# Multi-head cross-attention with output projection, residual and layer normalisation

A Trainium2 kernel in raw Bass, and a series of changes to it. Each change is traced through the code, then its result is given.

The kernel handles 16 batches in unrolled steps, each engine running its own program and meeting the others through counted semaphores. The tensor engine projects keys, values and queries from operands split into high and low parts, which the scalar and vector engines produce, and GpSimd forms the low halves of the values and of the probabilities. A full step takes row maxima through the two `ps_d` banks, scores through `ps_s`, weighted values through `ps_acc`, and query projections and the output through `ps_x`. Buffers needed only during setup and the first steps are allocated on the `early` stack, and later buffers such as `result` and `p32` reuse that memory. `S.wait` turns a step number into a semaphore count with `(a * self.first + c) // by`.

## The inputs

The reference program's inputs, by name, type and shape:

~~~text
x: float32 [16, 256, 256]
ctx_1024: float32 [16, 77, 256]
L0_xattn_W_qkv: float32 [768, 256]
L0_xattn_b_qkv: float32 [768]
L0_xattn_W_o: float32 [256, 256]
L0_xattn_b_o: float32 [256]
L0_xattn_ln_gamma: float32 [256]
L0_xattn_ln_beta: float32 [256]
~~~

## The kernel

This version passes the check below. Parts that the changes do not touch are left out, as marked.

~~~python
import math
from contextlib import ExitStack
import concourse.bass as bass
from concourse import mybir
F32 = mybir.dt.float32
F32R = mybir.dt.float32r
BF16 = mybir.dt.bfloat16
FP16 = mybir.dt.float16
U32 = mybir.dt.uint32
ALU = mybir.AluOpType
ACT = mybir.ActivationFunctionType
AX = mybir.AxisListType
B, SQ, D, SKV, H = 16, 256, 256, 77, 16
DK = D // H
P = 128
HALVES = 2
HH = H // HALVES
KC = D // P
QT = SQ // P
PAIR = 2 * SQ
PACKED = HH * SKV
TILES = -(-PACKED // P)
WIDE = TILES * P
UNITS = HALVES * TILES // 2
DMAX_HEADS = HH // 2
DMAX = QT * HALVES * 2
VW = DK + 1
VP = 2
V_TOP = 2.0 ** 14
V_TINY = 2.0 ** -100
GROUP = 4
GROUPS = B // GROUP
GK = GROUP * SKV
KSLOTS = 4
PSLOTS = 4
P32SLOTS = 2
MROWS = 32
WARM_PASSES = 18
LOW_TILES = 3
MIX_LOW = SKV * HH // 2 // P * P
MIX_HIGH = -(-SKV * HH // 2 // P) * P
MAX_ROWS = HALVES * HH
V_SPLIT = GROUP
V_PARTS = ((0, V_SPLIT), (V_SPLIT, B))
VROW = HALVES * VP * VW
BO_LOW = 32
LN_EPS = 1e-5
SCALE = 1.0 / math.sqrt(DK)
EXP_SHIFT = 10 * math.log(2.0)
LAST_STEP = B + 2
def segments():
    out = []
    for t in range(TILES):
        for h in range(HH):
            a, b = max(P * t, SKV * h), min(P * (t + 1), SKV * (h + 1))
            if a < b:
                out.append((t, h, a - P * t, a - SKV * h, b - a, len(out)))
    return out
SEGMENTS = segments()
NSEG = len(SEGMENTS)
# ... lines 61 to 72 left out
    def lin(self, a, c, by=1):
        return (a * self.first + c) // by
    def wait(self, eng, sem, a, c, by=1):
        if self.lin(a, c, by) > 0:
            eng.wait_ge(sem, self.lin(a, c, by))
    def batch(self, tensor, back, axis):
        return tensor[self.first - back] if axis == 0 else tensor[:, self.first - back]
def all_steps(emit):
    for s in range(LAST_STEP + 1):
        emit(Step(s))
def cross_attention_kernel(nc, xT, x, cT, wqT, wkT, wvT, woT, bias_cols, bias_rows, ident,
                           minus_low, minus_high, out):
    ctx = ExitStack()
    with ctx:
        def sb(name, shape, dt, stack=ctx):
            return stack.enter_context(nc.sbuf_tensor(name, shape, dt))
        def sem(name):
            return ctx.enter_context(nc.semaphore(name))
        wq_h, wq_l = sb("wq_h", [P, KC, D], F32R), sb("wq_l", [P, KC, D], F32R)
        wo_h, wo_l = sb("wo_h", [P, KC, D], F32R), sb("wo_l", [P, KC, D], F32R)
        kT = sb("kT", [P, B, HALVES, 2, SKV], F32R)
        kblk = sb("kblk", [P, KSLOTS, HALVES, 2, WIDE], F32R)
        vblk_all = sb("vblk", [P, B * HALVES * NSEG * VP * VW], FP16)
        vblk = [vblk_all[:, b0 * NSEG * VROW:b1 * NSEG * VROW]
                .rearrange("p (n b f v w) -> p n b f v w", n=NSEG, f=HALVES, v=VP, w=VW) for b0, b1 in V_PARTS]
        xT_raw = sb("xT_raw", [P, KC, PAIR], F32)
        xT_h, xT_l = sb("xT_h", [P, KC, PAIR], F32R), sb("xT_l", [P, KC, PAIR], F32R)
        q_low = [sb(f"q_low{n}", [P, HALVES, PAIR], F32R) for n in range(2)]
        q_high = [sb(f"q_high{n}", [P, HALVES, PAIR], F32R) for n in range(2)]
        q_lo = [sb(f"q_lo{n}", [P, HALVES, PAIR], F32R) for n in range(2)]
        warm_rows = sb("warm_rows", [P, SQ], BF16)
        c_max, w_max = sb("c_max", [P, GROUPS, KC], F32), sb("w_max", [P, KC], F32)
        v_scale, v_unscale = sb("v_scale", [P, GROUPS], F32), sb("v_unscale", [P, GROUPS], F32)
        ident_sb = sb("ident_sb", [P, P], F32)
        cols_sb = sb("cols_sb", [P, 3 * HALVES], F32)
        bq_sb, bk_sb, bv_sb = (cols_sb[:, HALVES * n:HALVES * (n + 1)] for n in range(3))
        rows_sb = sb("rows_sb", [P, 3 * D], F32)
        bo_sb, gamma_sb, beta_sb = (rows_sb[:, D * n:D * (n + 1)] for n in range(3))
        maxima = sb("maxima", [P, QT, MROWS], F32)
        bq_low, low_mask = sb("bq_low", [P, HALVES], F32), sb("low_mask", [P, 1], F32)
        shift, warm = sb("shift", [P, 1], F32), sb("warm", [P, 1], F32)
        recip = sb("recip", [P, HALVES, QT, HH], F32)
        bo_parts, pick = sb("bo_parts", [P, D], F32R), sb("pick", [P, P], F32R)
# ... lines 116 to 119 left out
        early = ExitStack()
        vparts_all = sb("vparts", [SKV, B * HH * VROW], FP16, early)
        vparts = [vparts_all[:, b0 * HH * VROW:b1 * HH * VROW]
                  .rearrange("p (h b f v w) -> p h b f v w", h=HH, f=HALVES, v=VP, w=VW) for b0, b1 in V_PARTS]
# ... lines 124 to 127 left out
        c_h, c_l = sb("c_h", [P, 2, KC, GK], F32R, early), sb("c_l", [P, 2, KC, GK], F32R, early)
        vwhole = sb("vwhole", [SKV, 2, 2, D], F32, early)
        early.close()
        q_mix = [sb("q_mix0", [P, HALVES, 2, PAIR], F32R)]
        result = sb("result", [P, 2, QT, D], F32)
        sb("under_vparts", [P, B * H * VP * VW // 2 - HALVES * 2 * PAIR - 2 * QT * D], F32)
        p32 = sb("p32", [P, P32SLOTS, 2, SQ], F32)
        p_h, p_l = sb("p_h", [P, PSLOTS, 2, SQ], FP16), sb("p_l", [P, PSLOTS, 2, SQ], FP16)
        ctx_n = sb("ctx_n", [P, QT, D], F32)
        ctx_h, ctx_l = sb("ctx_h", [P, HALVES, SQ], F32R), sb("ctx_l", [P, HALVES, SQ], F32R)
        x_rows = sb("x_rows", [P, 2, QT, D], F32)
        q_mix.append(sb("q_mix1", [P, HALVES, 2, PAIR], F32R))
        y = sb("y", [P, QT, D], F32)
        def bank(name, shape):
            return ctx.enter_context(nc.psum_tensor(name, shape, F32))
        ps_s = [bank(f"ps_s{n}", [P, 2, SQ]) for n in range(2)]
        ps_acc = [bank(f"ps_acc{n}", [P, 512]) for n in range(2)]
        ps_d = [bank(f"ps_d{n}", [P, 512]) for n in range(2)]
        ps_x = [bank(f"ps_x{n}", [P, 512]) for n in range(2)]
        ld_w = [sem(f"ld_w{n}") for n in range(4)]
# ... lines 148 to 159 left out
        cleared_k = [sem(f"cleared_k{n}") for n in range(2)]
        mask_ones, mask_set, bq_low_set = sem("mask_ones"), sem("mask_set"), sem("bq_low_set")
        cleared_v, cleared_parts, cleared_m = sem("cleared_v"), sem("cleared_parts"), sem("cleared_m")
        minus_set, minus_copied, shift_set = sem("minus_set"), sem("minus_copied"), sem("shift_set")
        w_hi, w_lo = sem("w_hi"), sem("w_lo")
        c_hi, c_lo = sem("c_hi"), sem("c_lo")
        bo_done = sem("bo_done")
        bo_hi, bo_split = sem("bo_hi"), sem("bo_split")
        pick_cleared, pick_set = sem("pick_cleared"), sem("pick_set")
        pe_bo, pe_k, pe_v = sem("pe_bo"), sem("pe_k"), sem("pe_v")
        k_hi, k_lo = sem("k_hi"), sem("k_lo")
        v_hi, v_lo = sem("v_hi"), sem("v_lo")
        warm_set = sem("warm_set")
        w_max_done, c_max_done, pe_bound = sem("w_max_done"), sem("c_max_done"), sem("pe_bound")
        unscale_set, scale_set = sem("unscale_set"), sem("scale_set")
        x_hi, x_lo = sem("x_hi"), sem("x_lo")
        pe_q, q_hi, q_lo_done = sem("pe_q"), sem("q_hi"), sem("q_lo_done")
        pe_d, max_done, pe_m, m_done = sem("pe_d"), sem("max_done"), sem("pe_m"), sem("m_done")
        pe_s, exp16, rest16 = sem("pe_s"), sem("exp16"), sem("rest16")
        pe_e, rec_done, norm_done = sem("pe_e"), sem("rec_done"), sem("norm_done")
        pe_t, ctx_hi, ctx_lo = sem("pe_t"), sem("ctx_hi"), sem("ctx_lo")
        pe_o, y_done = sem("pe_o"), sem("y_done")
        stats_done, var_done = sem("stats_done"), sem("var_done")
        half_set, eps_added, root_done = sem("half_set"), sem("eps_added"), sem("root_done")
        centred, scaled, result_done, finished = sem("centred"), sem("scaled"), sem("result_done"), sem("finished")
# ... lines 185 to 189 left out
        WK, WV, WQ, WO = range(4)
        split_w = {WK: (wk_h, wk_l), WV: (wv_h, wv_l), WQ: (wq_h, wq_l), WO: (wo_h, wo_l)}
        V_TASKS = B // 2
        def value_view(v, part):
            group = int(2 * v >= V_SPLIT)
            b = 2 * v - V_PARTS[group][0]
            return vparts[group][:, :, b:b + 2, :, part, 0:DK].rearrange("p h b f w -> p (b f) h w")
        def merged(t):
            return (t + 1) * P <= MIX_LOW or t * P >= MIX_HIGH
        def context_turned(s, f):
            return (ps_d[0], 0) if s == B and f else (ps_x[0], f * SQ)
        low_rows, high_rows = slice(P - MROWS, P), slice(0, MROWS)
        low_cols, high_cols = LOW_TILES * P, PACKED - LOW_TILES * P
# ... lines 203 to 207 left out
        def _(sp):
            def load_weight(n, w):
                sp.dma_start(w_raw[:, n], w.rearrange("(k p) n -> p k n", p=P)).then_inc(ld_w[n], 16)
            def load_k(batch, slot):
                for h in range(HH):
                    rows = slice(DK * h, DK * (h + 1))
                    sp.dma_start(
                        kblk[rows, 2 * slot:2 * slot + 2, :, :, SKV * h:SKV * (h + 1)].rearrange("p b f l k -> p (b f l) k").bitcast(F32),
                        kT[rows, bass.ds(batch, 2)].rearrange("p b f l k -> p (b f l) k").bitcast(F32)).then_inc(ld_k[slot], 16)
            def load_twins(slot):
                for to, rows, c0, c1 in ((slice(P // 2, P), slice(0, P // 2), 0, MIX_LOW),
                                         (slice(0, P // 2), slice(P // 2, P), MIX_HIGH, PACKED)):
                    sp.dma_start(kblk[to, 2 * slot:2 * slot + 2, :, 1, c0:c1].rearrange("p s f c -> p (s f) c").bitcast(F32),
                                 kblk[rows, 2 * slot:2 * slot + 2, :, 0, c0:c1]
                                 .rearrange("p s f c -> p (s f) c").bitcast(F32)).then_inc(ld_twin[slot], 16)
            def load_mix(slot):
                low, high = slice(0, P // 2), slice(P // 2, P)
                for part, to, source, rows in ((0, low, q_low, low), (0, high, q_lo, low),
                                               (1, low, q_lo, high), (1, high, q_high, high)):
                    sp.dma_start(q_mix[slot][to, :, part].bitcast(F32), source[slot][rows].bitcast(F32)).then_inc(ld_mix[slot], 16)
            def load_zero(slot):
                zeros = kblk[DK:2 * DK, :, :, 0, 2 * SKV:2 * SKV + P].rearrange("p s f c -> p (s f) c")
                sp.dma_start(q_high[slot][0:MAX_ROWS].rearrange("p f (n c) -> p (f n) c", c=P).bitcast(F32),
                             zeros.bitcast(F32)).then_inc(ld_zero[slot], 16)
            def move_minus(slot):
                for rows, c0, c1 in ((low_rows, 0, MIX_LOW), (high_rows, MIX_HIGH, PACKED)):
                    sp.dma_start(kblk[rows, 2 * slot:2 * slot + 2, :, 0, c0:c1].rearrange("p s f c -> p (s f) c").bitcast(F32),
                                 kblk[rows, 2 * slot:2 * slot + 2, :, 1, c0:c1]
                                 .rearrange("p s f c -> p (s f) c").bitcast(F32)).then_inc(minus_moved, 16)
            def load_v(part):
                b0, b1 = V_PARTS[part]
                sp.wait_ge(cleared_v, (1, 4)[part])
                for done in (v_hi, v_lo):
                    sp.wait_ge(done, b1 // 2)
                for t, h, row, key, n, seg in SEGMENTS:
                    sp.dma_start(vblk[part][row:row + n, seg].rearrange("p b f v w -> p (b f v w)"),
                                 vparts[part][key:key + n, h].rearrange("p b f v w -> p (b f v w)")).then_inc(ld_v[part], 16)
# ... lines 245 to 267 left out
            def step(S):
                s = S.first
                if S.load_x:
                    S.wait(sp, x_lo, 1, 4, by=2)
                    sp.dma_start(xT_raw[:], xT_v[:, :, bass.ds(S.lin(SQ, 4 * SQ), PAIR)]).then_inc(ld_xT, 16)
                if S.load_k:
                    if s == 2:
# ... lines 275 to 279 left out
                if S.scores:
                    if s == 0:
                        sp.wait_ge(pe_v, V_TASKS)
                        sp.wait_ge(pe_bo, 1)
                    S.wait(sp, y_done, 1, -1)
# ... lines 285 to 311 left out
        def _(pe):
            def mm(o, w, m, start, stop):
                return nc.tensor.matmul(o, w, m, start=start, stop=stop, skip_group_check=True)
            def three(o, w, m):
                for k in range(KC):
                    ins = chunk(o, w, m, k, k == 0)
                return ins
            def chunk(o, w, m, k, start):
                for a, b in ((0, 0), (0, 1), (1, 0)):
                    ins = mm(o, w(a, k), m(b, k), start and (a, b) == (0, 0), k == KC - 1 and (a, b) == (1, 0))
                return ins
            def project_k(g):
                if g:
                    pe.wait_ge(c_lo, g + 1)
                for f in range(HALVES):
                    if g == 0 and f == 0:
                        for i, (a, b) in enumerate(((0, 0), (1, 0), (0, 1))):
                            if i == 0:
                                pe.wait_ge(w_hi, 1)
                                pe.wait_ge(c_hi, 1)
                            elif i == 1:
                                pe.wait_ge(w_lo, 1)
                            else:
                                pe.wait_ge(c_lo, 1)
                            for k in range(KC):
                                ins = mm(ps_x[0][:, 0:GK], (wk_h, wk_l)[a][:, k, 0:P], (c_h, c_l)[b][:, 0, k, :],
                                         (i, k) == (0, 0), (i, k) == (2, KC - 1))
                        ins.then_inc(pe_k, 1)
                        continue
                    if g == 2:
                        pe.wait_ge(q_lo_done, f + 1)
                    elif g:
                        pe.wait_ge(k_lo, HALVES * (g - 1) + f + 1)
                    three(ps_x[f][:, 0:GK], lambda a, k: (wk_h, wk_l)[a][:, k, f * P:(f + 1) * P],
                          lambda b, k: (c_h, c_l)[b][:, g % 2, k, :]).then_inc(pe_k, 1)
            def bound_v(g):
                pe.wait_ge(w_max_done, 1)
                pe.wait_ge(c_max_done, g + 1)
                for k in range(KC):
                    ins = mm(ps_s[0][:, 0, g:g + 1], w_max[:, k:k + 1].to_broadcast([P, P]), c_max[:, g, k:k + 1],
                             k == 0, k == KC - 1)
                ins.then_inc(pe_bound, 1)
            def project_v(g, n):
                if n == 0:
                    bound_v(g)
                if g:
                    pe.wait_ge(v_hi, 2 * g + n - 1)
                for j in range(2):
                    at = (2 * n + j) * SKV
                    ins = three(ps_acc[n][0:SKV, j * D:(j + 1) * D],
                                lambda a, k: (c_h, c_l)[a][:, g % 2, k, at:at + SKV],
                                lambda b, k: (wv_h, wv_l)[b][:, k, :])
                ins.then_inc(pe_v, 1)
            def project_q(f):
                three(ps_x[f][:], lambda a, k: (wq_h, wq_l)[a][:, k, f * P:(f + 1) * P],
                      lambda b, k: (xT_h, xT_l)[b][:, k, :]).then_inc(pe_q, 1)
            pe.wait_ge(warm_set, 1)
            for _ in range(WARM_PASSES):
                mm(ps_d[1][:, 0:SQ], warm_rows[:, 0:P], warm_rows[:], True, True)
            project_k(0)
            pe.wait_ge(w_lo, 2)
            project_v(0, 0)
            project_v(0, 1)
            project_k(1)
            project_v(1, 0)
            pe.wait_ge(w_lo, 3)
            pe.wait_ge(x_lo, 1)
            for f in range(HALVES):
                pe.wait_ge(k_lo, HALVES + f + 1)
                project_q(f)
            def step(S, between={}):
                s = S.first
                nb = s + 1
                def max_bank(j):
                    return ps_d[((DMAX + 1) * nb + j) % 2]
                def max_scores(j):
                    n, t, f = j // 4, j // 2 % 2, j % 2
# ... lines 389 to 395 left out
                    else:
                        S.wait(pe, max_done, DMAX, DMAX + j - 1)
                    q0 = nb % 2 * SQ + t * P
                    if j == DMAX // 2 and nb % 2 == 0 and nb >= 4:
                        S.wait(pe, ld_zero[nb // 2 % 2], 16, 16 - 16 * (nb % 4), by=4)
                    mm(max_bank(j)[:, 0:DMAX_HEADS * SKV], (q_low, q_high)[n][nb // 2 % 2][:, f, q0:q0 + P],
                       kblk[:, nb % KSLOTS, f, 0, n * DMAX_HEADS * SKV:(n + 1) * DMAX_HEADS * SKV],
                       True, True).then_inc(pe_d, 1)
                def turn_maxima():
                    S.wait(pe, max_done, DMAX, 2 * DMAX)
                    for t in range(QT):
                        ins = nc.tensor.transpose(max_bank(DMAX)[0:MROWS, t * P:(t + 1) * P], maxima[:, t, :], ident_sb[:])
                    ins.then_inc(pe_m, 1)
                def score_tile(u, n):
# ... lines 410 to 414 left out
                    if u == 0 and n == 0:
                        S.wait(pe, m_done, 1, 1)
                        S.wait(pe, q_lo_done, 1, 2 - s % 2)
                        if s == 0:
                            pe.wait_ge(scale_set, GROUPS)
                            pe.wait_ge(minus_copied, 2 * (KSLOTS - 1) * 16)
                        elif s % 2 == 0 and s >= 4:
                            S.wait(pe, ld_twin[s // 2 % 2], 32, -32 * (s % 4), by=4)
                            S.wait(pe, ld_mix[s // 2 % 2], 16 * 4, -16 * 4 * (s % 4), by=4)
                    tile = slice(t * P, (t + 1) * P)
                    cols = slice(s % 2 * SQ, (s % 2 + 1) * SQ)
                    slot = s // 2 % 2
                    q = (q_low if t < LOW_TILES else q_high)[slot][:, f, cols]
                    o = ps_s[(UNITS * s + u) % 2][:, n, :]
                    mm(o, kblk[:, s % KSLOTS, f, 0, tile], q, True, False)
                    if s >= 4 and merged(t):
                        ins = mm(o, kblk[:, s % KSLOTS, f, 1, tile], q_mix[slot][:, f, t >= LOW_TILES, cols], False, True)
                    else:
                        mm(o, kblk[:, s % KSLOTS, f, 0, tile], q_lo[slot][:, f, cols], False, False)
                        ins = mm(o, kblk[:, s % KSLOTS, f, 1, tile], q, False, True)
                    if n == 1:
                        ins.then_inc(pe_s, 1)
                def weigh(u, n, back):
# ... lines 438 to 440 left out
                    heads = [x[1] for x in SEGMENTS if x[0] == t]
                    s0 = [x[5] for x in SEGMENTS if x[0] == t][0]
                    if n == 0:
                        S.wait(pe, rest16, UNITS, u + 1 - UNITS * back)
                    if t == 0:
                        S.wait(pe, norm_done, HALVES, f + 1 - HALVES * (back + 1))
                    if g == 0:
                        if s == V_SPLIT:
                            pe.wait_ge(ld_v[1], 16 * NSEG)
                        if s == 0:
                            pe.wait_ge(ld_v[0], 16 * NSEG)
                            pe.wait_ge(v_hi, V_TASKS)
                    part = int(s - back >= V_SPLIT)
                    values = vblk[part][:, s0:s0 + len(heads), s - back - V_PARTS[part][0], f]
                    for qt in range(QT):
                        at = (qt * HH + heads[0]) * VW
                        o = ps_acc[f][:, at:at + len(heads) * VW].rearrange("p (n w) -> p n w", w=VW)
                        for j, (p, v) in enumerate(((p_h, 0), (p_h, 1), (p_l, 0))):
                            ins = mm(o, p[:, slot, n, qt * P:(qt + 1) * P],
                                     values[:, :, v, :],
                                     t == 0 and qt == 0 and j == 0, t == TILES - 1 and qt == QT - 1 and j == 2)
                    if n == 1:
                        ins.then_inc(pe_e, 1)
                def turn_context(*halves):
                    S.wait(pe, norm_done, HALVES, halves[-1] - 1)
# ... lines 466 to 475 left out
                def project_out(*halves):
# ... lines 477 to 485 left out
                    for qt in range(QT):
                        if 0 in halves:
                            mm(ps_x[1][:, qt * D:(qt + 1) * D], pick[:], bo_parts[:], qt == 0 or len(halves) == HALVES, False)
                        for k in halves:
                            ins = chunk(ps_x[1][:, qt * D:(qt + 1) * D],
# ... lines 491 to 494 left out
                def next_q(f):
                    if s == 0:
                        pe.wait_ge(k_lo, HALVES * (GROUPS - 1) + f + 1)
                    if f == 0:
                        S.wait(pe, x_lo, 1, 4, by=2)
                        S.wait(pe, ctx_lo, 1, -1)
                    else:
                        S.wait(pe, y_done, 1, -1)
                    project_q(f)
# ... lines 504 to 535 left out
            def project_bias():
                for k in range(KC):
                    ins = mm(ps_s[1][:, 0, :], bv_sb[:, k:k + 1].to_broadcast([P, P]), w_raw[:, WO, k, :], k == 0, k == KC - 1)
                ins.then_inc(pe_bo, 1)
# ... lines 540 to 544 left out
            def bias_and_key():
                project_bias()
                project_k(2)
# ... lines 548 to 553 left out
        def _(act):
            copy, add = ACT.Copy, ACT.Identity
            weights = list(split_w.items())
            def load_context(g):
                act.dma_start(c_raw[:, g % 2], cT_v[:, :, g * GK:(g + 1) * GK]).then_inc(ld_c[g % 2], 16)
# ... lines 559 to 563 left out
            def weight_hi(n):
                w, (hi, _) = weights[n]
                act.wait_ge(ld_w[w], 16)
                nc.scalar.activation(hi[:], w_raw[:, w], copy).then_inc(w_hi, 1)
            def context_hi(g):
                act.wait_ge(ld_c[g % 2], 16 * (g // 2 + 1))
                if g >= 2:
                    act.wait_ge(pe_v, 2 * (g - 1))
                nc.scalar.activation(c_h[:, g % 2], c_raw[:, g % 2], copy).then_inc(c_hi, 1)
            def key_hi(g):
                for f in range(HALVES):
                    act.wait_ge(pe_k, HALVES * g + f + 1)
                    nc.scalar.activation(kT[:, GROUP * g:GROUP * (g + 1), f, 0, :],
                                         ps_x[f][:, 0:GK].rearrange("p (b k) -> p b k", k=SKV), add,
                                         bias=bk_sb[:, f:f + 1]).then_inc(k_hi, 1)
            def value_part(v, part):
                return value_view(v, part)
            def value_hi(v):
                act.wait_ge(pe_v, v + 1)
                act.wait_ge(scale_set, v // 2 + 1)
                if v >= 2:
                    act.wait_ge(v_lo, v - 1)
                nc.scalar.activation(vwhole[:, v % 2].rearrange("p b d -> p (b d)"), ps_acc[v % 2][0:SKV, :],
                                     copy, scale=v_scale[0:SKV, v // 2:v // 2 + 1])
                nc.scalar.activation(value_part(v, 0), ps_acc[v % 2][0:SKV, :].rearrange("p (c h w) -> p c h w", h=HH, w=DK),
                                     copy, scale=v_scale[0:SKV, v // 2:v // 2 + 1]).then_inc(v_hi, 1)
            def query_hi(f, slot):
                nc.scalar.activation(q_low[slot][:, f], ps_x[f][:], add, bias=bq_low[:, f:f + 1], scale=low_mask[:, 0:1])
                nc.scalar.activation(q_high[slot][:, f], ps_x[f][:], add, bias=bq_sb[:, f:f + 1]).then_inc(q_hi, 1)
            def split_x():
                nc.scalar.activation(xT_h[:], xT_raw[:], copy).then_inc(x_hi, 1)
            weight_hi(0)
            context_hi(0)
            weight_hi(1)
            act.wait_ge(ld_cols, 16)
            key_hi(0)
# ... lines 600 to 615 left out
            def step(S):
                s = S.first
                def exponentials(u):
                    S.wait(act, pe_s, UNITS, u + 1)
                    S.wait(act, rest16, UNITS, u + 1 - P32SLOTS)
                    S.wait(act, pe_e, UNITS, u + 1 - PSLOTS)
                    if s == 0 and u == 0:
                        act.wait_ge(pe_bo, 1)
                        act.wait_ge(w_lo, 4)
                    n = UNITS * s + u
                    nc.scalar.activation(p32[:, n % P32SLOTS], ps_s[n % 2][:], ACT.Exp, scale=SCALE)
                    nc.scalar.activation(p_h[:, n % PSLOTS], ps_s[n % 2][:], ACT.Exp, scale=SCALE).then_inc(exp16, 1)
                def context_hi_part(*halves):
                    f, n = halves[0], len(halves)
                    S.wait(act, pe_t, 1, f if s == B else 0)
                    S.wait(act, pe_o, 1, -1)
                    bank, at = context_turned(s, f)
                    nc.scalar.activation(ctx_h[:, f:f + n], bank[:, at:at + n * SQ].rearrange("p (f q) -> p f q", q=SQ),
                                         copy).then_inc(ctx_hi, 1)
                def write_maxima():
                    S.wait(act, pe_m, 1, 2)
                    if s == -1:
                        act.wait_ge(shift_set, 1)
                    nb = s + 1
                    cols = slice(nb % 2 * SQ, (nb % 2 + 1) * SQ)
                    m = ps_d[((DMAX + 1) * nb + DMAX) % 2][0:MROWS, 0:SQ].unsqueeze(1).broadcast_to([MROWS, HALVES, SQ])
                    nc.scalar.activation(q_low[nb // 2 % 2][low_rows, :, cols], m, add, bias=shift[low_rows, 0:1])
                    nc.scalar.activation(q_high[nb // 2 % 2][high_rows, :, cols], m, add,
                                         bias=shift[high_rows, 0:1]).then_inc(m_done, 1)
                for u in range(UNITS):
# ... lines 646 to 655 left out
                    if u == (2 if S.project_q else 1) and S.store and s < LAST_STEP:
                        S.wait(act, root_done, 1, -2)
                        S.wait(act, centred, QT, -2 * QT)
                        for t in range(QT):
                            r = result[:, (s - 3) % 2, t]
                            nc.scalar.activation(r, r, copy, scale=rs_y[:, (s - 3) % 2, t:t + 1]).then_inc(scaled, 1)
                    if s == B and u == 0:
                        context_hi_part(0)
# ... lines 664 to 683 left out
            step(Step(-1))
            value_hi(6)
            value_hi(7)
            all_steps(step)
        @block.vector
        def _(dve):
            weights = list(split_w.items())
            v_ = nc.vector
            def lo(out_, whole, hi):
                return v_.tensor_tensor(out_, whole, hi.bitcast(F32), ALU.subtract)
            def lo_biased(out_, whole, bias, hi):
                return v_.scalar_tensor_tensor(out_, whole, bias, hi.bitcast(F32), ALU.add, ALU.subtract)
            v_.memset(warm_rows[:], 0.0).then_inc(warm_set, 1)
            v_.memset(shift[:], -EXP_SHIFT / SCALE).then_inc(shift_set, 1)
            v_.memset(kblk[:, 0].bitcast(F32), 0.0).then_inc(cleared_k[0], 1)
            v_.memset(maxima[:], 0.0).then_inc(cleared_m, 1)
            v_.memset(low_mask[:], 1.0).then_inc(mask_ones, 1)
            dve.wait_ge(mask_ones, 1)
            v_.memset(low_mask[low_rows], 0.0).then_inc(mask_set, 1)
            v_.memset(pick[:].bitcast(F32), 0.0).then_inc(pick_cleared, 1)
            dve.wait_ge(pick_cleared, 1)
            v_.memset(pick[0:1].bitcast(F32), 1.0).then_inc(pick_set, 1)
            v_.memset(pick[BO_LOW:BO_LOW + 1].bitcast(F32), 1.0).then_inc(pick_set, 1)
            def weight_lo(n):
                w, (hi, low) = weights[n]
                dve.wait_ge(w_hi, n + 1)
                lo(low[:], w_raw[:, w], hi[:]).then_inc(w_lo, 1)
            def context_lo(g):
                dve.wait_ge(c_hi, g + 1)
                lo(c_l[:, g % 2], c_raw[:, g % 2], c_h[:, g % 2]).then_inc(c_lo, 1)
            def key_lo(g):
                for f in range(HALVES):
                    dve.wait_ge(k_hi, HALVES * g + f + 1)
                    part = kT[:, GROUP * g:GROUP * (g + 1), f]
                    lo_biased(part[:, :, 1, :], ps_x[f][:, 0:GK].rearrange("p (b k) -> p b k", k=SKV),
                              bk_sb[:, f:f + 1], part[:, :, 0, :]).then_inc(k_lo, 1)
            def value_part(v, part):
                return value_view(v, part)
            def context_max(g):
                dve.wait_ge(ld_c[g % 2], 16 * (g // 2 + 1))
                v_.tensor_reduce(c_max[:, g], c_raw[:, g % 2], AX.X, ALU.max, apply_absolute_value=True).then_inc(c_max_done, 1)
            def weight_max():
                dve.wait_ge(ld_w[WV], 16)
                v_.tensor_reduce(w_max[:], w_raw[:, WV], AX.X, ALU.max, apply_absolute_value=True).then_inc(w_max_done, 1)
            def value_scale(g):
                dve.wait_ge(pe_bound, g + 1)
                v_.tensor_scalar(v_unscale[:, g:g + 1], ps_s[0][:, 0, g:g + 1], V_TINY, 1.0 / V_TOP,
                                 ALU.max, ALU.mult).then_inc(unscale_set, 1)
                dve.wait_ge(unscale_set, g + 1)
                v_.reciprocal(v_scale[:, g:g + 1], v_unscale[:, g:g + 1]).then_inc(scale_set, 1)
            def query_lo(f, slot):
                lo_biased(q_lo[slot][:, f], ps_x[f][:], bq_sb[:, f:f + 1], q_high[slot][:, f]).then_inc(q_lo_done, 1)
            def split_x():
                lo(xT_l[:], xT_raw[:], xT_h[:]).then_inc(x_lo, 1)
            def set_minus():
                dve.wait_ge(cleared_k[0], 1)
                dve.wait_ge(ld_minus, 32)
                v_.tensor_copy(kblk[low_rows, 0, :, 1, 0:low_cols], stage_low).then_inc(minus_set, 1)
                v_.tensor_copy(kblk[high_rows, 0, :, 1, low_cols:PACKED], stage_high).then_inc(minus_set, 1)
            weight_lo(0)
            context_lo(0)
# ... lines 745 to 748 left out
            dve.wait_ge(mask_set, 1)
            v_.tensor_tensor(bq_low[:], bq_sb, low_mask[:].broadcast_to([P, HALVES]), ALU.mult).then_inc(bq_low_set, 1)
            key_lo(0)
            value_scale(0)
# ... lines 753 to 765 left out
            def step(S, between={}):
# ... lines 767 to 771 left out
                def accumulated(f):
                    return ps_acc[f][:, 0:QT * HH * VW].rearrange("p (t h w) -> p t h w", t=QT, w=VW)
                def max_of(j):
                    n, t, f = j // 4, j // 2 % 2, j % 2
                    S.wait(dve, pe_d, DMAX, DMAX + j + 1)
                    if j == 0:
                        S.wait(dve, pe_m, 1, 1)
                    h0 = f * HH + n * DMAX_HEADS
                    v_.tensor_reduce(maxima[:, t, h0:h0 + DMAX_HEADS],
                                     ps_d[((DMAX + 1) * (s + 1) + j) % 2][:, 0:DMAX_HEADS * SKV]
                                     .rearrange("p (h k) -> p h k", k=SKV), AX.X, ALU.max).then_inc(max_done, 1)
                    if j in between:
                        between[j]()
                def denominators(f):
                    S.wait(dve, pe_e, UNITS, 0 if f else UNITS // 2 + 1 - UNITS)
                    v_.reciprocal(recip[:, f], accumulated(f)[:, :, :, DK]).then_inc(rec_done, 1)
                def normalize(f):
                    S.wait(dve, rec_done, HALVES, f + 1 - HALVES)
                    if f == 0:
                        S.wait(dve, pe_t, 1, -1)
                    g = (s - 1) // GROUP
                    v_.scalar_tensor_tensor(ctx_n[:, :, f * P:(f + 1) * P].rearrange("p t (h w) -> p t h w", w=DK),
                                            accumulated(f)[:, :, :, 0:DK], v_unscale[:, g:g + 1],
                                            recip[:, f].unsqueeze(3).broadcast_to([P, QT, HH, DK]),
                                            ALU.mult, ALU.mult).then_inc(norm_done, 1)
                def residual():
                    S.wait(dve, pe_o, 1, -1)
                    S.wait(dve, ld_x[s % 2], 8, -8 * (s % 2))
                    if not last:
                        S.wait(dve, centred, QT, -2 * QT)
                    v_.tensor_tensor(y_s.rearrange("p t d -> p (t d)"), ps_x[1][:],
                                     x_rows[:, s % 2].rearrange("p t d -> p (t d)"), ALU.add).then_inc(y_done, 1)
                def statistics(t):
                    v_.bn_stats(stats[:, t], y_s[:, t]).then_inc(stats_done, 1)
                def aggregate():
                    S.wait(dve, eps_added, 1, -2)
                    for t in range(QT):
                        v_.bn_aggr(meanvar[:, t], stats[:, t]).then_inc(var_done, 1)
                def centre(t):
                    o = s % 2
                    if t == 0:
                        if s == 2:
                            dve.wait_ge(ld_v[1], 16 * NSEG)
                        S.wait(dve, var_done, QT, -QT)
                        S.wait(dve, st_out[o], 8, -16 - 8 * o)
                    v_.scalar_tensor_tensor(result[:, o, t], y_s[:, t], meanvar[:, t, 0:1], gamma_sb,
                                            ALU.subtract, ALU.mult).then_inc(centred, 1)
                def context_lo_part(*halves):
                    f, n = halves[0], len(halves)
                    S.wait(dve, ctx_hi, 1, f if s == B else 0)
                    S.wait(dve, pe_o, 1, -1)
                    bank, at = context_turned(s, f)
                    lo(ctx_l[:, f:f + n], bank[:, at:at + n * SQ].rearrange("p (f q) -> p f q", q=SQ),
                       ctx_h[:, f:f + n]).then_inc(ctx_lo, 1)
                def queries(f):
                    S.wait(dve, q_hi, 1, 3 + f)
                    query_lo(f, (s // 2 + 1) % 2)
                def when(on, *what):
                    if on:
                        for fn, *args in what:
                            fn(*args)
                if last:
# ... lines 834 to 844 left out
                    for t in range(QT):
                        r = result[:, (B - 1) % 2, t]
                        v_.scalar_tensor_tensor(r, r, rs_y[:, (B - 1) % 2, t:t + 1], beta_sb, ALU.mult, ALU.add).then_inc(finished, 1)
                    return
                when(S.output, (denominators, 0))
# ... lines 850 to 879 left out
            def output_bias():
                dve.wait_ge(ld_rows, 16)
                dve.wait_ge(pe_bo, 1)
                v_.tensor_tensor(bo_sb, ps_s[1][:, 0, :], bo_sb, ALU.add).then_inc(bo_done, 1)
                dve.wait_ge(bo_done, 1)
                v_.tensor_copy(bo_parts[:], bo_sb).then_inc(bo_hi, 1)
                low = slice(BO_LOW, 2 * BO_LOW)
                dve.wait_ge(bo_hi, 1)
                lo(bo_parts[low], bo_sb[low], bo_parts[low]).then_inc(bo_split, 1)
            def split_second_x():
                dve.wait_ge(x_hi, 2)
                split_x()
            step(Step(-1), {1: split_second_x, 3: lambda: (value_scale(2), context_lo(3), context_max(3)), 5: lambda: key_lo(2)})
            key_lo(3)
            value_scale(3)
            weight_lo(3)
            output_bias()
            all_steps(step)
        @block.gpsimd
        def _(pool):
            g_ = nc.gpsimd
            g_.memset(minus_half[:], -0.5).then_inc(half_set, 1)
            g_.memset(kblk[:, 1].bitcast(F32), 0.0).then_inc(cleared_k[1], 1)
            g_.memset(kblk[:, 2:KSLOTS].bitcast(F32), 0.0).then_inc(cleared_k[1], 1)
            denominators = vparts_all[:].rearrange("p (x v w) -> p x v w", v=VP, w=VW)
            g_.memset(denominators[:, :, 0, DK:VW], 1.0).then_inc(cleared_parts, 1)
            g_.memset(denominators[:, :, 1:VP, DK:VW], 0.0).then_inc(cleared_parts, 1)
            words = vblk_all[:].bitcast(U32)
            staged = (B - 2) * v_batch // 2
            def value_low(v):
                pool.wait_ge(v_hi, v + 1)
                g_.tensor_tensor(value_view(v, 1), vwhole[:, v % 2].rearrange("p b (f h w) -> p (b f) h w", h=HH, w=DK),
                                 value_view(v, 0), ALU.subtract).then_inc(v_lo, 1)
            first = V_SPLIT * v_batch // 2
            middle = (first + staged) // 2
            g_.memset(words[:, 0:first], 0).then_inc(cleared_v, 1)
            g_.memset(words[:, first:middle], 0).then_inc(cleared_v, 1)
            value_low(0)
            value_low(1)
            g_.memset(words[:, middle:staged], 0).then_inc(cleared_v, 1)
            value_low(2)
            value_low(3)
            pool.wait_ge(minus_set, 2)
            g_.memset(words[:, staged:], 0).then_inc(cleared_v, 1)
            for v in range(4, V_TASKS - 2):
                value_low(v)
            def step(S):
                s = S.first
                for u in range(UNITS):
                    if S.scores:
                        n = UNITS * s + u
                        S.wait(pool, exp16, UNITS, u + 1)
                        if s == 0 and u == 0:
                            pool.wait_ge(pe_k, HALVES * GROUPS)
                        g_.tensor_tensor(p_l[:, n % PSLOTS], p32[:, n % P32SLOTS], p_h[:, n % PSLOTS],
                                         ALU.subtract).then_inc(rest16, 1)
                    if s == 0 and u in (2, 3):
                        value_low(V_TASKS - 4 + u)
                    if u == (2 if s < B - 1 else 4) and S.store and s < LAST_STEP:
                        r = result[:, (s - 3) % 2]
                        S.wait(pool, scaled, QT, -2 * QT)
                        g_.tensor_tensor(r, r, beta_sb.unsqueeze(1).broadcast_to([P, QT, D]),
                                         ALU.add).then_inc(result_done, 1)
                if S.norm:
                    slot = s % 2
                    S.wait(pool, var_done, QT, -QT)
                    S.wait(pool, root_done, 1, -3)
                    g_.tensor_scalar(rs_v[:, slot], meanvar_all[:, int(s == B + 1), :, 1], LN_EPS, 1.0,
                                     ALU.add, ALU.mult).then_inc(eps_added, 1)
                    S.wait(pool, eps_added, 1, -1)
                    S.wait(pool, scaled, QT, -3 * QT)
                    if s == 2:
                        pool.wait_ge(half_set, 1)
                    g_.tensor_tensor(rs_y[:, slot], rs_v[:, slot], minus_half[:], ALU.pow).then_inc(root_done, 1)
            all_steps(step)
def kernel(x, ctx_1024, L0_xattn_W_qkv, L0_xattn_b_qkv, L0_xattn_W_o, L0_xattn_b_o, L0_xattn_ln_gamma,
# ... lines 956 to 976 left out
    ins = [nc.dram_tensor(f"in_{k}", list(a.shape), F32, kind="ExternalInput").ap() for k, a in arrays.items()]
    out = nc.dram_tensor("out_dram", [B * SQ, D], F32, kind="ExternalOutput").ap()
# ... lines 979 to 982 left out
~~~

## The check

Each version is built for the chip and then run in the instruction-level simulator with its race detector on. The run must end, and the outputs must be finite and agree with the reference within bounds. A version can fail by a data race (a PSUM bank conflict among them), a semaphore race, a deadlock, NaN or inf, wrong values, a read of memory that it has not written, or a refusal by the build. The simulator fills memory that was never written with NaN and refuses most reads of bytes that still belong to an earlier tile.

## Change 1, to the kernel above

~~~diff
--- before.py
+++ after.py
@@ -35,7 +35,6 @@
 PSLOTS = 4
 P32SLOTS = 2
 MROWS = 32
-WARM_PASSES = 18
 LOW_TILES = 3
 MIX_LOW = SKV * HH // 2 // P * P
 MIX_HIGH = -(-SKV * HH // 2 // P) * P
@@ -100,7 +99,6 @@
         q_low = [sb(f"q_low{n}", [P, HALVES, PAIR], F32R) for n in range(2)]
         q_high = [sb(f"q_high{n}", [P, HALVES, PAIR], F32R) for n in range(2)]
         q_lo = [sb(f"q_lo{n}", [P, HALVES, PAIR], F32R) for n in range(2)]
-        warm_rows = sb("warm_rows", [P, SQ], BF16)
         c_max, w_max = sb("c_max", [P, GROUPS, KC], F32), sb("w_max", [P, KC], F32)
         v_scale, v_unscale = sb("v_scale", [P, GROUPS], F32), sb("v_unscale", [P, GROUPS], F32)
         ident_sb = sb("ident_sb", [P, P], F32)
@@ -169,7 +167,6 @@
         pe_bo, pe_k, pe_v = sem("pe_bo"), sem("pe_k"), sem("pe_v")
         k_hi, k_lo = sem("k_hi"), sem("k_lo")
         v_hi, v_lo = sem("v_hi"), sem("v_lo")
-        warm_set = sem("warm_set")
         w_max_done, c_max_done, pe_bound = sem("w_max_done"), sem("c_max_done"), sem("pe_bound")
         unscale_set, scale_set = sem("unscale_set"), sem("scale_set")
         x_hi, x_lo = sem("x_hi"), sem("x_lo")
@@ -365,9 +362,6 @@
             def project_q(f):
                 three(ps_x[f][:], lambda a, k: (wq_h, wq_l)[a][:, k, f * P:(f + 1) * P],
                       lambda b, k: (xT_h, xT_l)[b][:, k, :]).then_inc(pe_q, 1)
-            pe.wait_ge(warm_set, 1)
-            for _ in range(WARM_PASSES):
-                mm(ps_d[1][:, 0:SQ], warm_rows[:, 0:P], warm_rows[:], True, True)
             project_k(0)
             pe.wait_ge(w_lo, 2)
             project_v(0, 0)
@@ -693,7 +687,6 @@
                 return v_.tensor_tensor(out_, whole, hi.bitcast(F32), ALU.subtract)
             def lo_biased(out_, whole, bias, hi):
                 return v_.scalar_tensor_tensor(out_, whole, bias, hi.bitcast(F32), ALU.add, ALU.subtract)
-            v_.memset(warm_rows[:], 0.0).then_inc(warm_set, 1)
             v_.memset(shift[:], -EXP_SHIFT / SCALE).then_inc(shift_set, 1)
             v_.memset(kblk[:, 0].bitcast(F32), 0.0).then_inc(cleared_k[0], 1)
             v_.memset(maxima[:], 0.0).then_inc(cleared_m, 1)
~~~

The change removes the warm-up: `WARM_PASSES`, the buffer `warm_rows`, its memset, the semaphore `warm_set`, and the tensor engine's opening wait and matmuls into `ps_d[1]`. Two things are to be checked: whether every read of `ps_d[1]` follows a write by `max_scores` or `turn_maxima` to the same elements, and whether the buffers allocated after `warm_rows` keep the overlaps that their waits protect when their addresses move.

`max_of(j)` reads `0:DMAX_HEADS * SKV`, 4 × 77 = 308 columns, and `max_scores(j)` writes those 308 columns of the same bank. At `Step(-1)`, `nb` is 0 and `ps_d[1]` is first used by j = 1. `S.wait(dve, pe_d, DMAX, DMAX + j + 1)` then gives -8 + 8 + 2 = 2, which is that matmul's increment, since the Trainium skill's TensorE page states that matmuls complete in program order. `write_maxima` reads `[0:MROWS, 0:SQ]`. The two transposes of `turn_maxima` fill columns 0-127 and 128-255 of those rows, and `S.wait(act, pe_m, 1, 2)` waits for count `nb` + 1. Each of these reads follows a full write.

`warm_rows` held 256 × 2 = 512 bytes per partition. The `early` tensors and those allocated after `early.close()` all come later, so both groups move by the same 512 bytes. `q_mix0`, `result` and `under_vparts` still total 2048 + 1024 + 1280 = 4352 words, exactly the 17408 bytes of `vparts`. `dve.wait_ge(ld_v[1], 16 * NSEG)` still separates the DMAs that read `vparts` from the writes of `result`.

Verdict: it passes the check.

Result: the version passed the check.

## Change 2, to the kernel above

~~~diff
--- before.py
+++ after.py
@@ -365,9 +365,6 @@
             def project_q(f):
                 three(ps_x[f][:], lambda a, k: (wq_h, wq_l)[a][:, k, f * P:(f + 1) * P],
                       lambda b, k: (xT_h, xT_l)[b][:, k, :]).then_inc(pe_q, 1)
-            pe.wait_ge(warm_set, 1)
-            for _ in range(WARM_PASSES):
-                mm(ps_d[1][:, 0:SQ], warm_rows[:, 0:P], warm_rows[:], True, True)
             project_k(0)
             pe.wait_ge(w_lo, 2)
             project_v(0, 0)
~~~

The change deletes the tensor engine's opening wait on `warm_set` and its warm-up matmuls into `ps_d[1]`, and keeps `warm_rows`, its memset and the semaphore. Two things are to be checked: whether the matmuls of `project_k(0)` are ordered after the writes of their operands by their own waits alone, and whether every element read from `ps_d[1]` is first written by `max_scores` or `turn_maxima`.

`project_k(0)` begins with `pe.wait_ge(w_hi, 1)` and `pe.wait_ge(c_hi, 1)`, raised by the activations of `weight_hi(0)` and `context_hi(0)` that write `wk_h` and `c_h[:, 0]`. Its second group waits for `w_lo` at 1, attached to the write of `wk_l`, and its third for `c_lo` at 1, attached to the write of `c_l[:, 0]`. For f = 1 it reads the same four tensors with no new wait. The Trainium skill's TensorE page states that matmuls start in program order, so these come behind the waits already met. The deleted wait on `warm_set` ordered the tensor engine only after the memset of `warm_rows`, which these matmuls do not read.

The warm-up wrote columns 0-255 of `ps_d[1]`, whereas `max_of` reads 308. `max_scores` writes all 308 with start and stop true, so it overwrites whatever the bank held, and `max_of` waits for `pe_d` at 8 × `nb` + j + 1. For odd `nb`, `write_maxima` reads 32 rows of 256 columns there, filled by the two transposes and covered by `pe_m` at `nb` + 1.

Verdict: it passes the check.

Result: the version passed the check.

## Change 3, to the kernel above

This one passes the check and is taken as given; later changes start from it.

~~~diff
--- before.py
+++ after.py
@@ -169,7 +169,7 @@
         pe_bo, pe_k, pe_v = sem("pe_bo"), sem("pe_k"), sem("pe_v")
         k_hi, k_lo = sem("k_hi"), sem("k_lo")
         v_hi, v_lo = sem("v_hi"), sem("v_lo")
-        warm_set = sem("warm_set")
+        warm_set, v_whole = sem("warm_set"), sem("v_whole")
         w_max_done, c_max_done, pe_bound = sem("w_max_done"), sem("c_max_done"), sem("pe_bound")
         unscale_set, scale_set = sem("unscale_set"), sem("scale_set")
         x_hi, x_lo = sem("x_hi"), sem("x_lo")
~~~

## Change 4, on top of change 3

~~~diff
--- before.py
+++ after.py
@@ -36,6 +36,7 @@
 P32SLOTS = 2
 MROWS = 32
 WARM_PASSES = 18
+ACT_WHOLE = 6
 LOW_TILES = 3
 MIX_LOW = SKV * HH // 2 // P * P
 MIX_HIGH = -(-SKV * HH // 2 // P) * P
@@ -450,6 +451,7 @@
                         if s == 0:
                             pe.wait_ge(ld_v[0], 16 * NSEG)
                             pe.wait_ge(v_hi, V_TASKS)
+                            pe.wait_ge(v_whole, V_TASKS - ACT_WHOLE)
                     part = int(s - back >= V_SPLIT)
                     values = vblk[part][:, s0:s0 + len(heads), s - back - V_PARTS[part][0], f]
                     for qt in range(QT):
@@ -581,10 +583,11 @@
             def value_hi(v):
                 act.wait_ge(pe_v, v + 1)
                 act.wait_ge(scale_set, v // 2 + 1)
-                if v >= 2:
+                if 2 <= v < ACT_WHOLE:
                     act.wait_ge(v_lo, v - 1)
-                nc.scalar.activation(vwhole[:, v % 2].rearrange("p b d -> p (b d)"), ps_acc[v % 2][0:SKV, :],
-                                     copy, scale=v_scale[0:SKV, v // 2:v // 2 + 1])
+                if v < ACT_WHOLE:
+                    nc.scalar.activation(vwhole[:, v % 2].rearrange("p b d -> p (b d)"), ps_acc[v % 2][0:SKV, :],
+                                         copy, scale=v_scale[0:SKV, v // 2:v // 2 + 1])
                 nc.scalar.activation(value_part(v, 0), ps_acc[v % 2][0:SKV, :].rearrange("p (c h w) -> p c h w", h=HH, w=DK),
                                      copy, scale=v_scale[0:SKV, v // 2:v // 2 + 1]).then_inc(v_hi, 1)
             def query_hi(f, slot):
@@ -722,6 +725,12 @@
             def context_max(g):
                 dve.wait_ge(ld_c[g % 2], 16 * (g // 2 + 1))
                 v_.tensor_reduce(c_max[:, g], c_raw[:, g % 2], AX.X, ALU.max, apply_absolute_value=True).then_inc(c_max_done, 1)
+            def value_whole(v):
+                dve.wait_ge(pe_v, v + 1)
+                dve.wait_ge(scale_set, v // 2 + 1)
+                dve.wait_ge(v_lo, v - 1)
+                v_.tensor_scalar(vwhole[:, v % 2].rearrange("p b d -> p (b d)"), ps_acc[v % 2][0:SKV, :],
+                                 v_scale[0:SKV, v // 2:v // 2 + 1], 0.0, ALU.mult, ALU.add).then_inc(v_whole, 1)
             def weight_max():
                 dve.wait_ge(ld_w[WV], 16)
                 v_.tensor_reduce(w_max[:], w_raw[:, WV], AX.X, ALU.max, apply_absolute_value=True).then_inc(w_max_done, 1)
@@ -893,6 +902,8 @@
             key_lo(3)
             value_scale(3)
             weight_lo(3)
+            value_whole(6)
+            value_whole(7)
             output_bias()
             all_steps(step)
         @block.gpsimd
@@ -908,6 +919,8 @@
             staged = (B - 2) * v_batch // 2
             def value_low(v):
                 pool.wait_ge(v_hi, v + 1)
+                if v >= ACT_WHOLE:
+                    pool.wait_ge(v_whole, v - ACT_WHOLE + 1)
                 g_.tensor_tensor(value_view(v, 1), vwhole[:, v % 2].rearrange("p b (f h w) -> p (b f) h w", h=HH, w=DK),
                                  value_view(v, 0), ALU.subtract).then_inc(v_lo, 1)
             first = V_SPLIT * v_batch // 2
~~~

The change moves the scaled copies into `vwhole` for tasks 6 and 7 from `value_hi` to a new vector-engine function, `value_whole`, signalled by `v_whole`. Two things are to be checked: whether each `vwhole` slot is rewritten only after `value_low(v - 2)` has read it and read only after `value_whole(v)` has filled it, and whether `weigh` overwrites `ps_acc` only after both engines have finished reading it.

`value_whole(6)` fills `vwhole` slot 0 after `dve.wait_ge(v_lo, v - 1)`, a count of 5, which `value_low(4)` reaches when it has read that slot. For task 7 the count is 6 and the slot 1. `value_low(6)` and `value_low(7)` wait for `v_whole` at 1 and 2. The slots are ordered.

In `weigh` the tensor engine waits for `v_hi` at 8 and `v_whole` at 2, so its new writes to `ps_acc` follow both engines' last reads of the projected values. What remains is the order between those two readers.

`value_hi(6)` on the scalar engine still reads `ps_acc[0]` for `value_part(6, 0)`, after `pe_v` at 7 and `scale_set` at 4. `value_whole(6)` reads the same 77 partitions of that bank after the same two counts. Its `v_lo` at 5 reaches back only to `value_hi(4)`, through `v_hi` at 5 in `value_low(4)`. Neither read of task 6 waits for the other. The Trainium skill's PSUM page states that two engines on one bank and quadrant at once collide, reads against reads included. Task 7 repeats the fault on `ps_acc[1]`, later in program order.

Verdict: it fails with a data race.

Result: the version failed with a data race.

~~~text
PsumBankConflict: PSUM bank conflict (core 0): DVE READ(ps_acc0) and the earlier Activation READ(ps_acc0) both use PSUM bank 2, partitions 0-31, and nothing orders them: the earlier instruction is Activation instruction #43 and engine DVE is only synchronized with Activation instructions through #40. Two engines may not access one 2048-byte PSUM bank within the same 32-partition quadrant at the same time, reads included and whether or not their bytes overlap (here partitions 0-76 on Activation and 0-76 on DVE): the bank is one single-ported RAM per partition and the hardware does not arbitrate. On trn2 the NEFF runs to completion and NRT reports TRAINIUM_NC_ERROR_TYPE_PSUM_COLLISION (NRT_EXEC_COMPLETED_WITH_ERR, code 1004), a colliding read can return corrupted data and a colliding Activation or DVE write is mostly dropped; measured for every pairing of a PE write, an Activation read or write and a DVE read or write in one block, clean across quadrants and across banks. Order the two with a semaphore wait, or put them on different banks. (neuron-cc's scheduler fences such pairs, in a pass concourse does not run; Tile serializes the accesses to each PSUM bank.)
[cut]
~~~
